# A change to a kernel

A Trainium2 kernel in raw Bass. Each change is traced through the code before it is run; then its result is given, and at the end why.

## The inputs

The reference program's inputs, by name, type and shape:

~~~text
L0_attn_inputs: float32 [8, 2048, 512]
L0_attn_W_rkv: float32 [512, 1536]
L0_attn_b_rkv: float32 [1536]
L0_attn_W_o: float32 [512, 512]
L0_attn_b_o: float32 [512]
L0_attn_nu_log: float32 [512]
L0_attn_gamma_log: float32 [512]
L0_ffn_W_r: float32 [512, 512]
L0_ffn_W_k: float32 [512, 512]
L0_ffn_W_v: float32 [512, 512]
L0_ffn_mu_r: float32 [512]
L0_ffn_mu_k: float32 [512]
~~~

## The kernel

This version passes the check below. Parts that the changes do not touch are left out, as marked.

~~~python
import math
from contextlib import ExitStack
import concourse.bass as bass
from concourse import mybir
F32 = mybir.dt.float32
F32R = mybir.dt.float32r
ALU = mybir.AluOpType
ACT = mybir.ActivationFunctionType
P = 128
H = 512
NC = H // P
TB = 512
NT = TB // P
HALF = TB // 2
HT = NT // 2
NH = 2
EPS_LN = 1e-5
EPS_DEN = 1e-6
class Step:
    def __init__(self, per_batch, s=None, batch=None, j=0, blocks=0):
        self.per_batch, self.batch, self.blocks = per_batch, batch, blocks
        self.s = s if batch is None else j
    def back(self, n):
        return Step(self.per_batch, self.s - n if self.batch is None else None, self.batch, self.s - n, self.blocks)
    def exists(self):
        return self.batch is not None or 0 <= self.s < self.blocks
    def first_of_batch(self):
        return self.s % self.per_batch == 0
    def first(self):
        return self.batch is None and self.s == 0
    def last(self):
        return self.batch is None and self.s == self.blocks - 1
    def in_finale(self):
        return self.batch is None and self.s >= self.blocks - 2
    def block(self):
        return self.s if self.batch is None else self.batch * self.per_batch + self.s
    def count(self, per_step, n):
        if self.batch is None:
            v = per_step * self.s + n
            return v if v > 0 else None
        return self.batch * (per_step * self.per_batch) + (per_step * self.s + n)
def wait(eng, sem, value):
    if value is not None:
        eng.wait_ge(sem, value)
OTHERS = [("WO", 0, 4), ("T", 0, 4), ("K", 0, 4), ("R", 0, 2), ("V", 0, 2), ("R", 2, 2), ("V", 2, 2)]
SLOTS = [(name, first + i) for name, first, n in OTHERS for i in range(n)]
NBANK = 4
WARM = 10
KEY, VALUE, GATE = range(3)
ORDER = (KEY, GATE, VALUE)
FINALE = [(name, back, first + i, bank + i) for name, back, first, n, bank in [
    ("WO", 1, 0, 4, 0), ("T", 1, 0, 4, 0), ("K", 1, 0, 4, 0), ("WO", 0, 0, 4, 4), ("R", 1, 0, 2, 0), ("V", 1, 0, 2, 2),
    ("T", 0, 0, 4, 4), ("R", 1, 2, 2, 0), ("V", 1, 2, 2, 2), ("K", 0, 0, 4, 4), ("R", 0, 0, 4, 0), ("V", 0, 0, 4, 4)]
    for i in range(n)]
def slot_of(name, index):
    return SLOTS.index((name, index))
def finale_of(s, name, index):
    back = s.blocks - 1 - s.s
    return [n for n, use in enumerate(FINALE) if use[:3] == (name, back, index)][0]
def program(nc, xT, x, w_rkv, w_o, w_r, w_k, w_v, b_rkv, b_o, nu_log, gamma_log, mu_r, mu_k, out, seq):
    tokens = x.shape[0]
    blocks = tokens // TB
    per_batch = seq // TB
    batches = blocks // per_batch
    assert len(SLOTS) % NBANK == 0 and (3 * NC) % NBANK == 0 and per_batch % 2 == 0
    x_rows = x.rearrange("(n p) h -> n p h", p=P)
    out_rows = out.rearrange("(n p) h -> n p h", p=P)
    with ExitStack() as ctx:
        def sb(name, shape, dt=F32):
            return ctx.enter_context(nc.sbuf_tensor(name, shape, dt))
        def sem(name):
            return ctx.enter_context(nc.semaphore(name))
        def split(name, shape):
            hi = sb(name + "_hi", shape, F32R)
            value = sb(name + "_f", shape, F32)
            size = 4 * math.prod(shape[1:])
            lo = nc.alloc_sbuf_tensor_at(name + "_lo", shape, F32R, offset=nc.sbuf_base - size)
            return hi, lo, value
        wrkv_at = math.ceil(nc.sbuf_base / P) * P
        wrkv_hi, wrkv_lo, wrkv_f = split("wrkv", [P, NC, 3, NC, P])
        wo_hi, wo_lo, wo_f = split("wo", [P, NC, H])
        wr_hi, wr_lo, wr_f = split("wr", [P, NC, H])
        wk_hi, wk_lo, wk_f = split("wk", [P, NC, H])
        wv_hi, wv_lo, wv_f = split("wv", [P, NC, H])
        x_hi, x_lo, x_f = split("x", [P, NC, TB])
        att_hi_at = nc.sbuf_base
        att_hi, att_lo, att_f = split("att", [P, NC, TB])
        xk_hi, xk_lo, xk_f = split("xk", [P, NC, TB])
        ka_hi, ka_lo, ka_f = xk_hi, xk_lo, xk_f
        xr_hi, xr_lo, xr_f = split("xr", [P, NC, HALF])
        half_size = 4 * NC * HALF
        xr_last_hi = nc.alloc_sbuf_tensor_at("xr_last_hi", [P, NC, HALF], F32R, offset=wrkv_at)
        xr_last_lo = nc.alloc_sbuf_tensor_at("xr_last_lo", [P, NC, HALF], F32R, offset=wrkv_at + half_size)
        xr_last_f = nc.alloc_sbuf_tensor_at("xr_last_f", [P, NC, HALF], F32, offset=wrkv_at + half_size)
        z_last = nc.alloc_sbuf_tensor_at("z_last", [P, NC, TB], F32, offset=att_hi_at)
        y = sb("y", [P, HT, H])
        z = sb("z", [P, NT, H])
        t = sb("t", [P, HT, H])
        gate = sb("gate", [P, 2, TB])
        key = sb("key", [P, 2, TB])
        kv = sb("kv", [P, TB])
        u2 = sb("u2", [P, TB])
        zT = sb("zT", [P, NC, TB + 1])
        bo = sb("bo", [P, H])
        ident = sb("ident", [P, P])
        carry = sb("carry", [P, 2, NC])
        b_sb = sb("b_sb", [P, 3, NC])
        vecs = sb("vecs", [P, 4, NC])
        neg_br = sb("neg_br", [P, NC])
        nu = sb("nu", [P, NC])
        lam = sb("lam", [P, NC])
        ngsum = sb("ngsum", [P, NC])
        gamma = sb("gamma", [P, NC])
        om_mu = sb("om_mu", [P, 2, NC])
        half_pow = sb("half_pow", [P, HT])
        eps_ln = sb("eps_ln", [P, HT])
        held = sb("held", [P, 1])
        st = sb("st", [P, 2, NT, 6])
        mv = sb("mv", [P, 2, NT, 2])
        ve = sb("ve", [P, 2, NT])
        rstd = sb("rstd", [P, 2, NT])
        shift = sb("shift", [P, 2, NT])
        zero = sb("zero", [P, NC, 1])
        bankA = [ctx.enter_context(nc.psum_tensor(f"bankA{i}", [P, TB], F32)) for i in range(NBANK)]
        bankB = [ctx.enter_context(nc.psum_tensor(f"bankB{i}", [P, 512], F32)) for i in range(NBANK)]
        def psum_of(s, name, index):
            if s.in_finale():
                bank = FINALE[finale_of(s, name, index)][3]
                return bankB[bank] if bank < NBANK else bankA[bank - NBANK]
            return bankB[slot_of(name, index) % NBANK]
        def inputs(s):
            return (xk_hi, xk_lo, xk_f) if s.first() else (x_hi, x_lo, x_f)
        def mixed_gate(s, half):
            return (xr_last_hi, xr_last_lo, xr_last_f) if s.last() and half else (xr_hi, xr_lo, xr_f)
        def mixed(s):
            return (x_hi, x_lo, x_f) if s.last() else (xk_hi, xk_lo, xk_f)
        def gate_rows(s, tile):
            return att_f[:, tile] if s.last() else t[:, tile % HT]
        def z_rows(s, tile):
            return z_last[:, :, tile * P:(tile + 1) * P] if s.last() else z[:, tile]
        def result_rows(s, tile):
            return att_f[:, tile] if s.last() else z[:, tile]
        def like_z(s, rows):
            return rows.rearrange("p (c n) -> p c n", c=NC) if s.last() else rows
        wA_loaded = [sem(f"wA_loaded{i}") for i in range(6)]
        wA_hi_made = [sem(f"wA_hi_made{i}") for i in range(6)]
        wA_lo_made = [sem(f"wA_lo_made{c}") for c in range(NC)]
        w_loaded = [sem(f"w_loaded{i}") for i in range(4)]
        w_hi_made = [sem(f"w_hi_made{i}") for i in range(4)]
        w_lo_made = [sem(f"w_lo_made{i}") for i in range(4)]
# ... lines 151 to 156 left out
        s_col0 = sem("previous_column")
        k_ready, v_ready, r_ready = sem("k_ready"), sem("v_ready"), sem("r_ready")
        last_gated, last_sum, last_stats = sem("last_gated"), sem("last_sum"), sem("last_stats")
        last_mean, last_var, last_rstd, last_out = sem("last_mean"), sem("last_var"), sem("last_rstd"), sem("last_out")
        ready = {n: sem(n + "_ready") for n in ("WO", "T", "R", "K", "V")}
        x_first = [sem(f"x_first{c}") for c in range(NC)]
        x_loaded = [sem(f"x_loaded{c}") for c in range(NC)]
        y_loaded = [sem(f"y_loaded{i}") for i in range(HT)]
# ... lines 165 to 188 left out
        def bank_free(eng, s, name, index):
            if s.in_finale():
                n = finale_of(s, name, index)
                bank = FINALE[n][3]
                users = [use for use in FINALE[:n] if use[3] == bank]
                if users:
                    what, back, i, _ = users[-1]
                    wait(eng, taken[what], Step(per_batch, s=blocks - 1 - back, blocks=blocks).count(NT, i + 1))
                elif bank < NBANK:
                    what, i = SLOTS[len(SLOTS) - NBANK + bank]
                    wait(eng, taken[what], Step(per_batch, s=blocks - 3, blocks=blocks).count(NT, i + 1))
                else:
                    group = 2 * NBANK + bank - NBANK
                    wait(eng, (key_exp, gate_exp, kv_made)[group % 3], s.count(NC, group // 3 + 1))
                return
            n = slot_of(name, index) - NBANK
            what, i = SLOTS[n % len(SLOTS)]
            wait(eng, taken[what], (s if n >= 0 else s.back(1)).count(NT, i + 1))
        pieces = [(0, slice(which, which + 1)) for which in ORDER] + [(c, slice(0, 3)) for c in range(1, NC)]
        w_A = [(wrkv_hi[:, c, n], wrkv_lo[:, c, n], wrkv_f[:, c, n], w_rkv[:, c, n]) for c, n in pieces]
        w_rest = [(wo_hi[:], wo_lo[:], wo_f[:], w_o), (wr_hi[:], wr_lo[:], wr_f[:], w_r),
                  (wk_hi[:], wk_lo[:], wk_f[:], w_k), (wv_hi[:], wv_lo[:], wv_f[:], w_v)]
        W_WO, W_R, W_K, W_V = range(4)
        GATE_SCALE = 0.5
        def steps(eng, first_block, step, finale):
            first_block(Step(per_batch, s=0, blocks=blocks))
            for s in range(1, per_batch - 1):
                step(Step(per_batch, s=s, blocks=blocks))
            with eng.Fori(1, batches) as batch:
                for j in range(-1, per_batch - 1):
                    step(Step(per_batch, batch=batch, j=j, blocks=blocks))
            finale(Step(per_batch, s=blocks - 1, blocks=blocks))
        block = ctx.enter_context(nc.Block())
        @block.sync
        def _(sp):
            def load(piece, loaded):
                _, _, value, source = piece
                sp.dma_start(value, source).then_inc(loaded, 16)
            def load_first(s):
                _, _, value = inputs(s)
                sp.dma_start(value[:, 0], xT[0, :, 0]).then_inc(x_first[0], 16)
                for c in range(1, NC):
                    sp.dma_start(value[:, c], xT[0, :, c]).then_inc(x_first[c], 16)
                load(w_A[1], wA_loaded[1])
                load(w_A[2], wA_loaded[2])
                for i in range(3, len(w_A)):
                    load(w_A[i], wA_loaded[i])
            def load_weight(i):
                if i == W_WO:
                    sp.dma_start(bo[:], b_o).then_inc(s_bo, 16)
                load(w_rest[i], w_loaded[i])
            def store(s, half):
                for tile in range(HT * half, HT * half + HT):
                    if not s.last() or tile < NT - 1:
                        sp.wait_ge(out_made, s.count(NT, tile + 1))
                    else:
                        sp.wait_ge(last_out, 1)
                    sp.dma_start(out_rows[s.block() * NT + tile], result_rows(s, tile)).then_inc(stored[tile], 16)
            def load_rows(s, half):
                for i in range(HT):
                    tile = HT * half + i
                    wait(sp, sum_begun, s.count(NT, tile - 1))
                    sp.dma_start(y[:, i], x_rows[s.block() * NT + tile]).then_inc(y_loaded[i], 16)
            def load_xT(s):
                if s.s != 1 or s.batch is not None:
                    sp.wait_ge(v_ready, s.back(1).count(NC, NC))
                for c in range(NC):
                    sp.dma_start(x_f[:, c], xT[s.block(), :, c]).then_inc(x_loaded[c], 16)
            def first_block(s):
                load_first(s)
                load_weight(W_WO)
                load_xT(s.back(-1))
                load_weight(W_K)
                load_rows(s, 0)
                load_weight(W_R)
                load_weight(W_V)
            def step(s):
                s1, s2 = s.back(1), s.back(2)
                load_rows(s1, 1)
                if s2.exists():
                    store(s2, 1)
                load_rows(s, 0)
                load_xT(s.back(-1))
                store(s1, 0)
# ... lines 273 to 280 left out
                store(s, 0)
                store(s, 1)
            steps(sp, first_block, step, finale)
            for tile in range(NT):
                sp.wait_ge(stored[tile], 16 * blocks)
        @block.gpsimd
        def _(pool):
            pool.memset(zT[:, :, 0:1], 0.0).then_inc(s_col0, 1)
            pool.memset(zero[:], 0.0).then_inc(s_const, 1)
            pool.memset(half_pow[:], -0.5).then_inc(s_const, 1)
            pool.memset(eps_ln[:], EPS_LN).then_inc(s_const, 1)
            pool.memset(ident[:], 0.0).then_inc(s_id, 1)
            pool.wait_ge(s_id, 1)
            pool.affine_select(out=ident[:], in_=ident[:], compare_op=ALU.not_equal, fill=1.0,
                               base=0, pattern=[[-1, P]], channel_multiplier=1).then_inc(s_id, 1)
            def weight_A_low(c, place):
                which = ORDER[place]
                pool.wait_ge(wA_hi_made[place if c == 0 else 2 + c], 1)
                pool.tensor_tensor(wrkv_lo[:, c, which], wrkv_f[:, c, which], wrkv_hi[:, c, which], ALU.subtract)\
                    .then_inc(wA_lo_made[c], 1)
            def weight_low(i, c):
                hi, lo, value, _ = w_rest[i]
                pool.wait_ge(w_hi_made[i], 1)
                pool.tensor_tensor(lo[:, c], value[:, c], hi[:, c], ALU.subtract).then_inc(w_lo_made[i], 1)
            def x_low(s, c):
                pool.wait_ge(x_hi_made, s.count(NC, c + 1))
                hi, lo, value = inputs(s)
                pool.tensor_tensor(lo[:, c], value[:, c], hi[:, c], ALU.subtract).then_inc(x_lo_made, 1)
            def att(s, c):
                pool.wait_ge(num_made, s.count(NC, c + 1))
                pool.wait_ge(rec_made, s.count(NC, c + 1))
                pool.tensor_tensor(att_f[:, c], att_f[:, c], gate[:, c % 2], ALU.mult).then_inc(att_made, 1)
            def att_low(s, c):
                pool.wait_ge(att_hi_made, s.count(NC, c + 1))
                pool.tensor_tensor(att_lo[:, c], att_f[:, c], att_hi[:, c], ALU.subtract).then_inc(att_lo_made, 1)
            def inverse_std(s, which, half):
                tiles = slice(HT * half, HT * half + HT)
                n = HT
                pool.wait_ge(ln_mean[which], s.count(NT, HT * half + HT))
                pool.tensor_tensor(ve[:, which, tiles], mv[:, which, tiles, 1], eps_ln[:, 0:n], ALU.add)\
                    .then_inc(ln_var[which], 1)
                pool.tensor_tensor(shift[:, which, tiles], zero[:, 0:n, 0], mv[:, which, tiles, 0], ALU.subtract)\
                    .then_inc(ln_negated[which], 1)
                pool.wait_ge(ln_var[which], s.count(NH, half + 1))
                pool.tensor_tensor(rstd[:, which, tiles], ve[:, which, tiles], half_pow[:, 0:n], ALU.pow)\
                    .then_inc(ln_rstd[which], 1)
                pool.wait_ge(ln_negated[which], s.count(NH, half + 1))
                pool.wait_ge(ln_rstd[which], s.count(NH, half + 1))
                pool.tensor_tensor(shift[:, which, tiles], shift[:, which, tiles], rstd[:, which, tiles], ALU.mult)\
                    .then_inc(ln_shift[which], 1)
            def mixed_keys_low(s):
                for c in range(NC):
                    pool.wait_ge(xk_hi_made, s.count(NC, c + 1))
                    hi, lo, value = mixed(s)
                    pool.tensor_tensor(lo[:, c], value[:, c], hi[:, c], ALU.subtract).then_inc(xk_lo_made, 1)
            def mixed_gate_low(s, half):
                pool.wait_ge(xr_hi_made, s.count(NH, half + 1))
                hi, lo, value = mixed_gate(s, half)
                pool.tensor_tensor(lo[:], value[:], hi[:], ALU.subtract).then_inc(xr_lo_made, 1)
            def tile_factors(s, tile):
                one = slice(tile, tile + 1)
# ... lines 342 to 345 left out
                pool.wait_ge(ln_var[1], s.count(NH, tile + 1))
                pool.tensor_tensor(rstd[:, 1, one], ve[:, 1, one], half_pow[:, 0:1], ALU.pow).then_inc(ln_rstd[1], 1)
                pool.wait_ge(ln_negated[1], s.count(NH, tile + 1))
                pool.wait_ge(ln_rstd[1], s.count(NH, tile + 1))
                pool.tensor_tensor(shift[:, 1, one], shift[:, 1, one], rstd[:, 1, one], ALU.mult).then_inc(ln_shift[1], 1)
            def last_factor(s):
                tile = NT - 1
                pool.wait_ge(last_var, 1)
                pool.tensor_tensor(rstd[:, 1, tile:NT], ve[:, 1, tile:NT], half_pow[:, 0:1], ALU.pow)\
                    .then_inc(last_rstd, 1)
            def tile_residual(s, tile):
                pool.wait_ge(o_made, s.count(NT, tile + 1))
                pool.tensor_tensor(like_z(s, result_rows(s, tile)), like_z(s, gate_rows(s, tile)), z_rows(s, tile),
                                   ALU.add).then_inc(y2_made, 1)
            def residual(s, half):
                for tile in range(HT * half, HT * half + HT):
                    tile_residual(s, tile)
            def first_block(s):
                for c in range(1, NC):
                    for place in range(3):
                        weight_A_low(c, place)
                att(s, 0)
                for c in range(NC):
                    weight_low(W_WO, c)
                att(s, 1)
                att_low(s, 0)
                for c in range(NC):
                    x_low(s.back(-1), c)
                att(s, 2)
                att_low(s, 1)
                att_low(s, 2)
                att(s, 3)
                att_low(s, 3)
            def step(s):
                s1, s2 = s.back(1), s.back(2)
                if s2.exists():
                    residual(s2, 1)
                    inverse_std(s2, 1, 1)
                inverse_std(s1, 0, 0)
                inverse_std(s1, 0, 1)
                if s1.first():
                    for c in range(NC):
                        weight_low(W_R, c)
                att(s, 0)
                if s1.first():
                    for c in range(NC):
                        weight_low(W_K, c)
                mixed_keys_low(s1)
                att(s, 1)
                att_low(s, 0)
                mixed_gate_low(s1, 0)
                att(s, 2)
                mixed_gate_low(s1, 1)
                if s1.first():
                    for c in range(NC):
                        weight_low(W_V, c)
                att_low(s, 1)
                residual(s1, 0)
                att_low(s, 2)
                inverse_std(s1, 1, 0)
                att(s, 3)
                att_low(s, 3)
# ... lines 408 to 439 left out
        def _(act):
            def x_high(s, c):
                if s.first():
                    act.wait_ge(x_first[c], 16)
                else:
                    act.wait_ge(x_loaded[c], s.count(16, 0))
                if s.batch is None and s.s == 1 and c == 0:
                    act.wait_ge(columns_written, WARM)
                if s.batch is not None or s.s > 1:
                    act.wait_ge(v_ready, s.back(1).count(NC, NC))
                hi, _, value = inputs(s)
                act.activation(hi[:, c], value[:, c], ACT.Copy).then_inc(x_hi_made, 1)
            def load_constants():
                _, _, value, source = w_A[0]
                act.dma_start(value, source).then_inc(wA_loaded[0], 16)
                act.dma_start(b_sb[:], b_rkv).then_inc(s_small, 16)
                for i, v in enumerate((nu_log, gamma_log, mu_r, mu_k)):
                    act.dma_start(vecs[:, i], v).then_inc(s_small, 16)
            def weight_A_high(i):
                hi, _, value, _ = w_A[i]
                act.wait_ge(wA_loaded[i], 16)
                act.activation(hi, value, ACT.Copy).then_inc(wA_hi_made[i], 1)
            def weight_high(i):
                hi, _, value, _ = w_rest[i]
                act.wait_ge(w_loaded[i], 16)
                if i == W_V:
                    act.activation(value, value, ACT.Copy, scale=GATE_SCALE).then_inc(wv_halved, 1)
                    act.wait_ge(wv_halved, 1)
                act.activation(hi, value, ACT.Copy).then_inc(w_hi_made[i], 1)
            def decay():
                act.wait_ge(s_small, 80)
                act.activation(nu[:], vecs[:, 0], ACT.Exp).then_inc(s_actc, 1)
                act.wait_ge(s_actc, 1)
                act.activation(lam[:], nu[:], ACT.Exp, scale=-1.0).then_inc(s_actc, 1)
            def gamma_exp():
                act.wait_ge(s_dvec, 1)
                act.activation(gamma[:], ngsum[:], ACT.Exp).then_inc(s_actc, 1)
            def exp_key(s, c):
                act.wait_ge(k_ready, s.count(NC, c + 1))
                if s.first() and c == 0:
                    act.wait_ge(s_small, 80)
                wait(act, scale_made, s.count(NC, c - 1))
                act.activation(key[:, c % 2], bankA[(3 * c) % NBANK][:], ACT.Exp, bias=b_sb[:, 0, c:c + 1])\
                    .then_inc(key_exp, 1)
            def exp_gate(s, c):
                act.wait_ge(r_ready, s.count(NC, c + 1))
                if s.first() and c == 0:
                    act.wait_ge(s_dvec, 3)
                wait(act, att_made, s.count(NC, c - 1))
                act.activation(gate[:, c % 2], bankA[(3 * c + 1) % NBANK][:], ACT.Exp, bias=neg_br[:, c:c + 1],
                               scale=-1.0).then_inc(gate_exp, 1)
                act.wait_ge(gate_exp, s.count(NC, c + 1))
                act.activation(gate[:, c % 2], gate[:, c % 2], ACT.Copy, bias=1.0).then_inc(gate_plus1, 1)
            def att_high(s, c):
                act.wait_ge(att_made, s.count(NC, c + 1))
                act.activation(att_hi[:, c], att_f[:, c], ACT.Copy).then_inc(att_hi_made, 1)
            def copy_zT(s):
                act.wait_ge(s_col0, s.count(1, 1))
                for c in range(NC):
                    act.wait_ge(ready["T"], s.count(NT, c + 1))
                    act.activation(zT[:, c, 1:TB + 1], psum_of(s, "T", c)[:], ACT.Copy).then_inc(zT_copied, 1)
            def previous_keys(s):
                if s.last() or s.first():
                    act.wait_ge(v_ready, s.count(NC, NC))
                else:
                    wait(act, ready["V"], s.count(NT, 0))
                _, _, value = mixed(s)
# ... lines 507 to 510 left out
            def previous_gate(s, half):
                act.wait_ge(zT_copied, s.count(NC, NC))
                if not (s.last() and half):
                    wait(act, ready["R"], s.count(NT, HT * half))
                _, _, value = mixed_gate(s, half)
                for c in range(NC):
                    act.activation(value[:, c], zT[:, c, HALF * half:HALF * half + HALF], ACT.Copy,
                                   scale=om_mu[:, 0, c:c + 1]).then_inc(xr_scaled, 1)
            def normalise_sum(s, half):
                act.wait_ge(ln_shift[0], s.count(NH, half + 1))
                for tile in range(HT * half, HT * half + HT):
                    if not s.last():
                        wait(act, stored[tile], s.back(1).count(16, 16))
                    act.activation(z_rows(s, tile), like_z(s, psum_of(s, "WO", tile)[:]), ACT.Identity,
                                   bias=shift[:, 0, tile:tile + 1], scale=rstd[:, 0, tile:tile + 1]).then_inc(z_made, 1)
            def tile_normalise(s, tile):
                act.wait_ge(ln_shift[1], s.count(NH, tile + 1))
                act.activation(result_rows(s, tile), result_rows(s, tile), ACT.Identity,
                               bias=shift[:, 1, tile:tile + 1], scale=rstd[:, 1, tile:tile + 1]).then_inc(out_made, 1)
            def normalise_result(s, half):
                act.wait_ge(ln_shift[1], s.count(NH, half + 1))
                for tile in range(HT * half, HT * half + HT):
                    act.activation(result_rows(s, tile), result_rows(s, tile), ACT.Identity,
                                   bias=shift[:, 1, tile:tile + 1], scale=rstd[:, 1, tile:tile + 1])\
                        .then_inc(out_made, 1)
            def mixed_keys_high(s):
                hi, _, value = mixed(s)
                for c in range(NC):
                    act.wait_ge(xk_made, s.count(NC, c + 1))
                    act.activation(hi[:, c], value[:, c], ACT.Copy).then_inc(xk_hi_made, 1)
            def mixed_gate_high(s, half):
                act.wait_ge(xr_made, s.count(NH * NC, NC * half + NC))
                hi, _, value = mixed_gate(s, half)
                act.activation(hi[:], value[:], ACT.Copy).then_inc(xr_hi_made, 1)
            def last_column(s):
                act.wait_ge(xk_made, s.count(NC, NC))
                act.wait_ge(xr_made, s.count(NH * NC, NH * NC))
                if s.back(-1).first_of_batch():
                    act.activation(zT[:, :, 0:1], zero[:], ACT.Copy).then_inc(s_col0, 1)
                else:
                    act.activation(zT[:, :, 0:1], zT[:, :, TB:TB + 1], ACT.Copy).then_inc(s_col0, 1)
            def tanh(s, half):
                for tile in range(HT * half, HT * half + HT):
                    act.wait_ge(ready["R"], s.count(NT, tile + 1))
                    if s.last():
                        act.wait_ge(ready["WO"], s.count(NT, NT))
                    else:
                        wait(act, y2_made, s.count(NT, tile - 1))
                    act.activation(gate_rows(s, tile), psum_of(s, "R", tile)[:], ACT.Tanh, scale=0.5)\
                        .then_inc(tanh_made, 1)
            def key_square(s, d):
                if s.last():
                    wait(act, ready["V"], s.back(1).count(NT, NT))
                    act.wait_ge(ready["K"], s.count(NT, d + 1))
                else:
                    act.wait_ge(ready["K"], s.count(NT, NT))
                act.activation(ka_f[:, d], psum_of(s, "K", d)[:], ACT.Relu).then_inc(relu_made, 1)
# ... lines 568 to 571 left out
            def first_block(s):
                load_constants()
                weight_A_high(0)
                for c in range(NC):
                    x_high(s, c)
                weight_A_high(1)
                weight_A_high(2)
                decay()
                weight_A_high(3)
                gamma_exp()
                weight_A_high(4)
                weight_A_high(5)
                exp_key(s, 0)
                exp_key(s, 1)
                exp_gate(s, 0)
                weight_high(W_WO)
                exp_gate(s, 1)
                exp_key(s, 2)
                exp_gate(s, 2)
                att_high(s, 0)
                weight_high(W_K)
                exp_key(s, 3)
                exp_gate(s, 3)
                for c in range(NC):
                    x_high(s.back(-1), c)
                att_high(s, 1)
                att_high(s, 2)
                weight_high(W_R)
                weight_high(W_V)
                att_high(s, 3)
            def step(s):
                s1, s2 = s.back(1), s.back(2)
                exp_key(s, 0)
                exp_key(s, 1)
                exp_gate(s, 0)
                if s2.exists():
                    normalise_result(s2, 1)
                normalise_sum(s1, 0)
                normalise_sum(s1, 1)
                exp_gate(s, 1)
                copy_zT(s1)
                previous_keys(s1)
                mixed_keys_high(s1)
                exp_key(s, 2)
                exp_gate(s, 2)
                previous_gate(s1, 0)
                mixed_gate_high(s1, 0)
                att_high(s, 0)
                exp_key(s, 3)
                key_square(s1, 0)
                key_square(s1, 1)
                key_square(s1, 2)
                key_square(s1, 3)
                previous_gate(s1, 1)
                exp_gate(s, 3)
                mixed_gate_high(s1, 1)
                tanh(s1, 0)
                att_high(s, 1)
                att_high(s, 2)
                for c in range(NC):
                    x_high(s.back(-1), c)
                last_column(s1)
                tanh(s1, 1)
                normalise_result(s1, 0)
                att_high(s, 3)
# ... lines 637 to 674 left out
                mixed_gate_high(s, 0)
                normalise_result(s1, 1)
                key_square(s, 0)
                key_square(s, 1)
                tanh(s, 0)
                previous_gate(s, 1)
                key_square(s, 2)
                mixed_gate_high(s, 1)
                key_square(s, 3)
                tanh(s, 1)
                for tile in range(NT - 1):
                    tile_normalise(s, tile)
            steps(act, first_block, step, finale)
        @block.vector
        def _(dve):
            def weight_A_low(c, place):
                which = ORDER[place]
                dve.wait_ge(wA_hi_made[place if c == 0 else 2 + c], 1)
                dve.tensor_tensor(wrkv_lo[:, c, which], wrkv_f[:, c, which], wrkv_hi[:, c, which], ALU.subtract)\
                    .then_inc(wA_lo_made[c], 1)
            def x_low(s, c):
                dve.wait_ge(x_hi_made, s.count(NC, c + 1))
                hi, lo, value = inputs(s)
                dve.tensor_tensor(lo[:, c], value[:, c], hi[:, c], ALU.subtract)\
                    .then_inc(x_first_lo if s.first() else x_lo_made, 1)
            def zero_operand():
                dve.memset(x_hi[:, 0].bitcast(F32), 0.0).then_inc(zeroed, 1)
            def constants():
                dve.wait_ge(s_small, 80)
                dve.tensor_tensor(ngsum[:], vecs[:, 0], vecs[:, 1], ALU.add).then_inc(s_dvec, 1)
                dve.tensor_scalar(neg_br[:], b_sb[:, 2], -1.0, None, ALU.mult).then_inc(s_dvec, 1)
                dve.tensor_scalar(om_mu[:], vecs[:, 2:4], -1.0, 1.0, ALU.mult, ALU.add).then_inc(s_dvec, 1)
            def gamma_minus1():
                dve.wait_ge(s_actc, 3)
                dve.tensor_scalar(gamma[:], gamma[:], -1.0, None, ALU.add).then_inc(s_dvec, 1)
                dve.wait_ge(s_dvec, 4)
            def state(s, which, c):
                return 0.0 if s.first_of_batch() else carry[:, which, c:c + 1]
            def denominator(s, c):
                lam_c = lam[:, c:c + 1].to_broadcast([P, TB])
                dve.wait_ge(key_exp, s.count(NC, c + 1))
                wait(dve, u2_saved, s.count(NC, c))
                wait(dve, den_made, s.count(NC, c))
                dve.tensor_tensor_scan(u2[:], lam_c, key[:, c % 2], state(s, 1, c), ALU.mult, ALU.add)\
                    .then_inc(u2_scanned, 1)
                dve.wait_ge(v_ready, s.count(NC, c + 1))
                wait(dve, num_made, s.count(NC, c))
                dve.scalar_tensor_tensor(out=kv[:], in0=bankA[(3 * c + 2) % NBANK][:], scalar=b_sb[:, 1, c:c + 1],
                                         in1=key[:, c % 2], op0=ALU.add, op1=ALU.mult).then_inc(kv_made, 1)
                dve.wait_ge(u2_scanned, s.count(NC, c + 1))
                dve.tensor_copy(carry[:, 1, c:c + 1], u2[:, TB - 1:TB]).then_inc(u2_saved, 1)
                dve.wait_ge(kv_made, s.count(NC, c + 1))
                dve.scalar_tensor_tensor(out=key[:, c % 2], in0=key[:, c % 2], scalar=gamma[:, c:c + 1], in1=u2[:],
                                         op0=ALU.mult, op1=ALU.add).then_inc(den_made, 1)
                dve.wait_ge(den_made, s.count(NC, c + 1))
                dve.wait_ge(gate_plus1, s.count(NC, c + 1))
                dve.scalar_tensor_tensor(out=gate[:, c % 2], in0=key[:, c % 2], scalar=EPS_DEN, in1=gate[:, c % 2],
                                         op0=ALU.add, op1=ALU.mult).then_inc(scale_made, 1)
                dve.wait_ge(scale_made, s.count(NC, c + 1))
                dve.reciprocal(gate[:, c % 2], gate[:, c % 2]).then_inc(rec_made, 1)
            def numerator(s, c):
                lam_c = lam[:, c:c + 1].to_broadcast([P, TB])
                wait(dve, ready["WO"], s.back(1).count(NT, NT))
                dve.wait_ge(kv_made, s.count(NC, c + 1))
                wait(dve, u1_saved, s.count(NC, c))
                dve.tensor_tensor_scan(att_f[:, c], lam_c, kv[:], state(s, 0, c), ALU.mult, ALU.add)\
                    .then_inc(u1_scanned, 1)
                dve.wait_ge(u1_scanned, s.count(NC, c + 1))
                dve.tensor_copy(carry[:, 0, c:c + 1], att_f[:, c, TB - 1:TB]).then_inc(u1_saved, 1)
                dve.wait_ge(u1_saved, s.count(NC, c + 1))
                dve.scalar_tensor_tensor(out=att_f[:, c], in0=kv[:], scalar=gamma[:, c:c + 1], in1=att_f[:, c],
                                         op0=ALU.mult, op1=ALU.add).then_inc(num_made, 1)
            def statistics(s, which, half, rows, made):
                tiles = range(HT * half, HT * half + HT)
                for tile in tiles:
                    dve.wait_ge(made, s.count(NT, tile + 1))
                    dve.bn_stats(st[:, which, tile], rows(s, tile)).then_inc(ln_stats[which], 1)
                dve.wait_ge(ln_stats[which], s.count(NT, tiles.stop))
                dve.memset(held[:], 0.0)
                for tile in tiles:
                    dve.bn_aggr(mv[:, which, tile], st[:, which, tile]).then_inc(ln_mean[which], 1)
            def begin_sum(s, half):
                for tile in range(HT * half, HT * half + HT):
                    dve.wait_ge(y_loaded[tile % HT], s.count(32, 16 * (tile // HT) + 16))
                    if s.first() and tile == 0:
                        dve.wait_ge(s_bo, 16)
                    bank_free(dve, s, "WO", tile)
                    if s.first():
                        dve.wait_ge(columns_written, WARM)
                    dve.tensor_tensor(psum_of(s, "WO", tile)[:], y[:, tile % HT], bo[:], ALU.add).then_inc(sum_begun, 1)
            def sum_rows(s, tile):
                return psum_of(s, "WO", tile)[:]
            def mix_keys(s):
                _, _, value = mixed(s)
                for c in range(NC):
                    dve.wait_ge(xk_scaled, s.count(NC, c + 1))
                    dve.scalar_tensor_tensor(out=value[:, c], in0=zT[:, c, 1:TB + 1], scalar=vecs[:, 3, c:c + 1],
                                             in1=value[:, c], op0=ALU.mult, op1=ALU.add).then_inc(xk_made, 1)
            def mix_gate(s, half):
                _, _, value = mixed_gate(s, half)
                for c in range(NC):
                    dve.wait_ge(xr_scaled, s.count(NH * NC, NC * half + c + 1))
                    dve.scalar_tensor_tensor(out=value[:, c], in0=zT[:, c, HALF * half + 1:HALF * half + HALF + 1],
                                             scalar=vecs[:, 2, c:c + 1], in1=value[:, c], op0=ALU.mult, op1=ALU.add)\
                        .then_inc(xr_made, 1)
            def key_low(s, d):
                dve.wait_ge(sq_made, s.count(NT, d + 1))
                dve.tensor_tensor(ka_lo[:, d], ka_f[:, d], ka_hi[:, d], ALU.subtract).then_inc(ka_lo_made, 1)
            def last_rows(s):
# ... lines 784 to 795 left out
                dve.wait_ge(last_mean, 1)
                dve.tensor_scalar(ve[:, 1, tile:NT], mv[:, 1, tile:NT, 1], EPS_LN, None, ALU.add).then_inc(last_var, 1)
                dve.wait_ge(last_rstd, 1)
                dve.tensor_scalar(rows, rows, mv[:, 1, tile, 0:1], rstd[:, 1, tile:NT], ALU.subtract, ALU.mult)\
                    .then_inc(last_out, 1)
            def tile_gated(s, tile):
                rows = gate_rows(s, tile)
                dve.wait_ge(ready["V"], s.count(NT, tile + 1))
                dve.wait_ge(tanh_made, s.count(NT, tile + 1))
                dve.scalar_tensor_tensor(out=rows, in0=rows, scalar=1.0, in1=psum_of(s, "V", tile)[:],
                                         op0=ALU.add, op1=ALU.mult).then_inc(o_made, 1)
            def tile_statistics(s, tile):
                dve.wait_ge(y2_made, s.count(NT, tile + 1))
                dve.bn_stats(st[:, 1, tile], result_rows(s, tile)).then_inc(ln_stats[1], 1)
                dve.wait_ge(ln_stats[1], s.count(NT, tile + 1))
                dve.bn_aggr(mv[:, 1, tile], st[:, 1, tile]).then_inc(ln_mean[1], 1)
            def gated_values(s, half):
                for tile in range(HT * half, HT * half + HT):
                    dve.wait_ge(ready["V"], s.count(NT, tile + 1))
                    dve.wait_ge(tanh_made, s.count(NT, tile + 1))
                    rows = gate_rows(s, tile)
                    dve.scalar_tensor_tensor(out=rows, in0=rows, scalar=1.0, in1=psum_of(s, "V", tile)[:],
                                             op0=ALU.add, op1=ALU.mult).then_inc(o_made, 1)
            def first_block(s):
                zero_operand()
                weight_A_low(0, 0)
                for c in range(NC):
                    x_low(s, c)
                weight_A_low(0, 1)
                weight_A_low(0, 2)
                constants()
                gamma_minus1()
                denominator(s, 0)
                numerator(s, 0)
                denominator(s, 1)
                numerator(s, 1)
                denominator(s, 2)
                numerator(s, 2)
                denominator(s, 3)
                numerator(s, 3)
            def step(s):
                s1, s2 = s.back(1), s.back(2)
                if s2.exists():
                    gated_values(s2, 1)
                begin_sum(s1, 0)
                begin_sum(s1, 1)
                denominator(s, 0)
                if s2.exists():
                    statistics(s2, 1, 1, result_rows, y2_made)
                statistics(s1, 0, 0, sum_rows, ready["WO"])
                statistics(s1, 0, 1, sum_rows, ready["WO"])
                numerator(s, 0)
                denominator(s, 1)
                mix_keys(s1)
                mix_gate(s1, 0)
                numerator(s, 1)
                denominator(s, 2)
                key_low(s1, 0)
                numerator(s, 2)
                key_low(s1, 1)
                key_low(s1, 2)
                key_low(s1, 3)
                mix_gate(s1, 1)
                denominator(s, 3)
                gated_values(s1, 0)
                statistics(s1, 1, 0, result_rows, y2_made)
                for c in range(NC):
                    x_low(s.back(-1), c)
                numerator(s, 3)
# ... lines 865 to 902 left out
                tile_gated(s, 0)
                tile_statistics(s, 0)
                tile_gated(s, 1)
                tile_statistics(s, 1)
                tile_gated(s, 2)
                tile_statistics(s, 2)
                last_rows(s)
            steps(dve, first_block, step, finale)
        @block.tensor
        def _(pe):
            def project(s, c, place):
                which = ORDER[place]
                n = 3 * c + place
                m = n - NBANK
                of = s if m >= 0 else s.back(1)
                m %= 3 * NC
                wait(pe, (key_exp, gate_exp, kv_made)[m % 3], of.count(NC, m // 3 + 1))
                bank = bankA[n % NBANK]
                hi, lo, _ = inputs(s)
                if s.first():
                    pe.wait_ge(wA_lo_made[c], place + 1)
                for h in range(NC):
                    if n == 0 and s.first():
                        pe.wait_ge(x_first_lo, h + 1)
                    elif n == 0:
                        pe.wait_ge(x_lo_made, s.count(NC, h + 1 - NC))
                    w_hi, w_lo = wrkv_hi[:, c, which, h], wrkv_lo[:, c, which, h]
                    pe.matmul(bank[:], w_hi, hi[:, h], start=(h == 0), stop=False)
                    pe.matmul(bank[:], w_hi, lo[:, h], start=False, stop=False)
                    last = pe.matmul(bank[:], w_lo, hi[:, h], start=False, stop=(h == NC - 1))
                last.then_inc((k_ready, v_ready, r_ready)[which], 1)
            def write_columns():
                pe.wait_ge(zeroed, 1)
                for i in range(WARM):
                    pe.matmul(bankB[i % NBANK][:], x_hi[:, 0, 0:P], x_hi[:, 0], start=True, stop=True)\
                        .then_inc(columns_written, 1)
            def rows_product(s, name, index, a_hi, a_lo, tokens_at, w_hi, w_lo, begun=False):
                bank = psum_of(s, name, index)
                for c in range(NC):
                    hi, lo = a_hi[:, c, tokens_at:tokens_at + P], a_lo[:, c, tokens_at:tokens_at + P]
                    pe.matmul(bank[:], hi, w_hi[:, c], start=(c == 0 and not begun), stop=False, skip_group_check=begun)
                    pe.matmul(bank[:], hi, w_lo[:, c], start=False, stop=False, skip_group_check=begun)
                    last = pe.matmul(bank[:], lo, w_hi[:, c], start=False, stop=(c == NC - 1), skip_group_check=begun)
                last.then_inc(ready[name], 1)
            def attention_out(s, half):
                for tile in range(HT * half, HT * half + HT):
                    pe.wait_ge(sum_begun, s.count(NT, tile + 1))
                    if tile == 0:
                        pe.wait_ge(att_lo_made, s.count(NC, NC))
                    if s.first():
                        pe.wait_ge(w_lo_made[W_WO], NC)
                    rows_product(s, "WO", tile, att_hi, att_lo, tile * P, wo_hi, wo_lo, begun=True)
            def transposes(s):
                pe.wait_ge(z_made, s.count(NT, NT))
                if s.first():
                    pe.wait_ge(s_id, 2)
                for c in range(NC):
                    bank_free(pe, s, "T", c)
                    for tile in range(NT):
                        rows = z_last[:, c, tile * P:(tile + 1) * P] if s.last() else z[:, tile, c * P:(c + 1) * P]
                        last = pe.transpose(psum_of(s, "T", c)[:, tile * P:(tile + 1) * P], rows, ident[:])
                    last.then_inc(ready["T"], 1)
            def receptance(s, half):
                hi, lo, _ = mixed_gate(s, half)
                for i in range(HT):
                    bank_free(pe, s, "R", HT * half + i)
                    pe.wait_ge(xr_lo_made, s.count(NH, half + 1))
                    if s.first():
                        pe.wait_ge(w_lo_made[W_R], NC)
                    rows_product(s, "R", HT * half + i, hi, lo, i * P, wr_hi, wr_lo)
            def keys(s):
                if s.first():
                    pe.wait_ge(w_lo_made[W_K], NC)
                for d in range(NC):
                    bank_free(pe, s, "K", d)
                    bank, cols = psum_of(s, "K", d), slice(d * P, (d + 1) * P)
                    hi, lo, _ = mixed(s)
                    for c in range(NC):
                        if d == 0:
                            pe.wait_ge(xk_lo_made, s.count(NC, c + 1))
                        pe.matmul(bank[:], wk_hi[:, c, cols], hi[:, c], start=(c == 0), stop=False)
                        pe.matmul(bank[:], wk_hi[:, c, cols], lo[:, c], start=False, stop=False)
                        last = pe.matmul(bank[:], wk_lo[:, c, cols], hi[:, c], start=False, stop=(c == NC - 1))
                    last.then_inc(ready["K"], 1)
            def values(s, half):
                for i in range(HT):
                    tile = HT * half + i
                    bank_free(pe, s, "V", tile)
                    pe.wait_ge(ka_lo_made, s.count(NT, NT))
                    if s.first():
                        pe.wait_ge(w_lo_made[W_V], NC)
                    rows_product(s, "V", tile, ka_hi, ka_lo, tile * P, wv_hi, wv_lo)
            def first_block(s):
                write_columns()
                for c in range(NC):
                    for place in range(3):
                        project(s, c, place)
            def step(s):
                s1 = s.back(1)
                project(s, 0, 0)
                project(s, 0, 1)
                project(s, 0, 2)
                project(s, 1, 0)
                attention_out(s1, 0)
                attention_out(s1, 1)
                project(s, 1, 1)
                project(s, 1, 2)
                project(s, 2, 0)
                transposes(s1)
                project(s, 2, 1)
                project(s, 2, 2)
                project(s, 3, 0)
                keys(s1)
                project(s, 3, 1)
                receptance(s1, 0)
                project(s, 3, 2)
                values(s1, 0)
                receptance(s1, 1)
                values(s1, 1)
# ... lines 1022 to 1052 left out
def kernel(**inputs):
    import numpy as np
    import concourse.bacc as bacc
    from concourse.bass_utils import run_bass_kernel_spmd
    x = np.asarray(inputs["L0_attn_inputs"])
    B, L, Hx = x.shape
    tokens = B * L
# ... lines 1060 to 1062 left out
    def by_input(m):
        return np.asarray(m).reshape(NC, P, H).transpose(1, 0, 2)
    def by_channel(v):
        return np.asarray(v).reshape(NC, P).T
# ... lines 1067 to 1081 left out
    for name, a in arrays.items():
        a = np.ascontiguousarray(a)
        sent[f"in_{name}"] = a
        aps.append(nc.dram_tensor(f"in_{name}", a.shape, mybir.dt.from_np(a.dtype), kind="ExternalInput").ap())
    out = nc.dram_tensor("out", (tokens, Hx), F32, kind="ExternalOutput").ap()
# ... lines 1087 to 1090 left out
~~~

## The check

Each version is built for the chip and then run in the instruction-level simulator with its race detector on. The run must end, and the outputs must be finite and agree with the reference within bounds. A version can fail by a data race, a semaphore race, a deadlock, NaN or inf, wrong values, a read of memory that it has not written, or a refusal by the build. The simulator fills memory that was never written with NaN and refuses most reads of bytes that still belong to an earlier tile. The race detector takes semaphore waits and drains, with what follows from them, as order. Queue order serves between TensorE's matmuls and transposes, except in the row-tile case below; on another engine it does not order a compute instruction's write after an earlier compute instruction's read, whatever the distance. It also counts as data races, when nothing orders them, two engines on one PSUM bank and 32-partition quadrant, reads included; two matmuls from different row tiles of one tiling mode into one bank and quadrant; and two Pool instructions in which different Q7 cores both read or both write the same 16 partitions, the cores being counted from each operand's start partition. A wait on an engine's compute instruction covers its earlier compute instructions. Most reads of SBUF or PSUM bytes last written under another tensor's name are refused, padding included.

## Change 1, to the kernel above

~~~diff
--- before.py
+++ after.py
@@ -28,6 +28,8 @@
         return self.s % self.per_batch == 0
     def first(self):
         return self.batch is None and self.s == 0
+    def second(self):
+        return self.batch is None and self.s == 1
     def last(self):
         return self.batch is None and self.s == self.blocks - 1
     def in_finale(self):
@@ -45,7 +47,8 @@
 OTHERS = [("WO", 0, 4), ("T", 0, 4), ("K", 0, 4), ("R", 0, 2), ("V", 0, 2), ("R", 2, 2), ("V", 2, 2)]
 SLOTS = [(name, first + i) for name, first, n in OTHERS for i in range(n)]
 NBANK = 4
-WARM = 10
+EXACT = (0, 3)
+WARM = 7
 KEY, VALUE, GATE = range(3)
 ORDER = (KEY, GATE, VALUE)
 FINALE = [(name, back, first + i, bank + i) for name, back, first, n, bank in [
@@ -94,7 +97,9 @@
         xr_last_f = nc.alloc_sbuf_tensor_at("xr_last_f", [P, NC, HALF], F32, offset=wrkv_at + half_size)
         z_last = nc.alloc_sbuf_tensor_at("z_last", [P, NC, TB], F32, offset=att_hi_at)
         y = sb("y", [P, HT, H])
+        z_at = nc.sbuf_base
         z = sb("z", [P, NT, H])
+        x_first_low = nc.alloc_sbuf_tensor_at("x_first_low", [P, NC, TB], F32R, offset=z_at)
         t = sb("t", [P, HT, H])
         gate = sb("gate", [P, 2, TB])
         key = sb("key", [P, 2, TB])
@@ -129,7 +134,7 @@
                 return bankB[bank] if bank < NBANK else bankA[bank - NBANK]
             return bankB[slot_of(name, index) % NBANK]
         def inputs(s):
-            return (xk_hi, xk_lo, xk_f) if s.first() else (x_hi, x_lo, x_f)
+            return (xk_hi, x_first_low, xk_f) if s.first() else (x_hi, x_lo, x_f)
         def mixed_gate(s, half):
             return (xr_last_hi, xr_last_lo, xr_last_f) if s.last() and half else (xr_hi, xr_lo, xr_f)
         def mixed(s):
@@ -296,6 +301,8 @@
             def weight_A_low(c, place):
                 which = ORDER[place]
                 pool.wait_ge(wA_hi_made[place if c == 0 else 2 + c], 1)
+                if c in EXACT:
+                    pool.wait_ge((k_ready, v_ready, r_ready)[which], c + 1)
                 pool.tensor_tensor(wrkv_lo[:, c, which], wrkv_f[:, c, which], wrkv_hi[:, c, which], ALU.subtract)\
                     .then_inc(wA_lo_made[c], 1)
             def weight_low(i, c):
@@ -690,6 +697,8 @@
             def weight_A_low(c, place):
                 which = ORDER[place]
                 dve.wait_ge(wA_hi_made[place if c == 0 else 2 + c], 1)
+                if c in EXACT:
+                    dve.wait_ge((k_ready, v_ready, r_ready)[which], c + 1)
                 dve.tensor_tensor(wrkv_lo[:, c, which], wrkv_f[:, c, which], wrkv_hi[:, c, which], ALU.subtract)\
                     .then_inc(wA_lo_made[c], 1)
             def x_low(s, c):
@@ -918,18 +927,25 @@
                 m %= 3 * NC
                 wait(pe, (key_exp, gate_exp, kv_made)[m % 3], of.count(NC, m // 3 + 1))
                 bank = bankA[n % NBANK]
-                hi, lo, _ = inputs(s)
-                if s.first():
+                hi, lo, value = inputs(s)
+                if s.first() and c in EXACT:
+                    pe.wait_ge(wA_loaded[place if c == 0 else 2 + c], 16)
+                elif s.first() or s.second() and c in EXACT:
                     pe.wait_ge(wA_lo_made[c], place + 1)
                 for h in range(NC):
-                    if n == 0 and s.first():
+                    w_hi, w_lo, w_f = wrkv_hi[:, c, which, h], wrkv_lo[:, c, which, h], wrkv_f[:, c, which, h]
+                    if s.first() and n == 0:
+                        pe.wait_ge(x_first[h], 16)
+                    elif s.first() and c not in EXACT and place == 0:
                         pe.wait_ge(x_first_lo, h + 1)
                     elif n == 0:
                         pe.wait_ge(x_lo_made, s.count(NC, h + 1 - NC))
-                    w_hi, w_lo = wrkv_hi[:, c, which, h], wrkv_lo[:, c, which, h]
-                    pe.matmul(bank[:], w_hi, hi[:, h], start=(h == 0), stop=False)
-                    pe.matmul(bank[:], w_hi, lo[:, h], start=False, stop=False)
-                    last = pe.matmul(bank[:], w_lo, hi[:, h], start=False, stop=(h == NC - 1))
+                    if s.first() and c in EXACT:
+                        last = pe.matmul(bank[:], w_f, value[:, h], start=(h == 0), stop=(h == NC - 1))
+                    else:
+                        pe.matmul(bank[:], w_hi, hi[:, h], start=(h == 0), stop=False)
+                        pe.matmul(bank[:], w_hi, lo[:, h], start=False, stop=False)
+                        last = pe.matmul(bank[:], w_lo, hi[:, h], start=False, stop=(h == NC - 1))
                 last.then_inc((k_ready, v_ready, r_ready)[which], 1)
             def write_columns():
                 pe.wait_ge(zeroed, 1)
~~~

### Trace

1. The hunks, in the diff's order.
   - `second()` is added to `Step`.
   - `EXACT = (0, 3)` is added, and `WARM` goes from 10 to 7.
   - `x_first_low`, F32R [P, NC, TB], is laid over `z` at `z_at`.
   - `inputs(s)` returns `x_first_low` as the low part for block 0.
   - Pool's `weight_A_low` gets a wait on k/v/r_ready >= c + 1 for c in EXACT.
   - Vector's `weight_A_low` gets the same wait.
   - `project` uses `w_f` and `value` (F32) for c in EXACT in block 0, waiting on `wA_loaded` and `x_first`. The low-part waits move to c = 1 in block 0 and to `second()`.

2. `WARM = 7`. `write_columns` issues i = 0..6 on banks `i % 4` = 0,1,2,3,0,1,2, so every bankB is still written. The other users wait for `columns_written` >= WARM, which is 7 and is reached. No wait is left with the literal 10 in the printed lines. This closes.

3. Does `x_first_low` fit, and who writes it? It needs 4 * 4 * 512 = 8192 bytes per partition. `z` is [P, 4, 512] F32, also 8192 bytes, so the overlay is exact and adds no space. The writer is Vector's `x_low` in block 0, through `inputs(s)`, and it increments `x_first_lo`. The readers are `project` for c = 1 and 2, where n = 3 waits `x_first_lo` >= h + 1, up to 4. The n = 4..8 matmuls come later on TensorE's queue, behind that wait.

4. Does ACT's first `z` write overtake those reads? `normalise_sum` of block 0 waits `ln_shift[0]`, made by Pool after `ln_mean[0]`, made by Vector after `ready["WO"]`. That increment comes from TensorE after all of block 0's projections, and a wait covers earlier instructions of the same engine. The overlay is ordered.

5. Are the F32 operands intact when read? `lo` shares the bytes of `value` through `offset=nc.sbuf_base - size`. For xk_f, block 0 no longer writes `xk_lo`, so `value[:, h]` keeps the DMA's bytes. TensorE waits `x_first[h]` >= 16 at n = 0 for h = 0..3, and these waits serve n = 1, 2, 9, 10 and 11 as well. For wrkv_f, `wA_loaded[place if c == 0 else 2 + c]` gives indices 0, 1, 2 for c = 0 and 5 for c = 3, matching `pieces`. The low write over those bytes follows k/r/v_ready. With ORDER = (KEY, GATE, VALUE) = (0, 2, 1), `(k_ready, v_ready, r_ready)[which]` picks k, r, v for places 0, 1, 2, the semaphore that `project` increments. Both matmul operands are F32 in SBUF, with 128 stationary columns and 512 moving columns, so one output fills one bank. Flags are start at h = 0 and stop at h = 3. This closes.

6. Does the new wait on Vector block the start? Its queue is `zero_operand`, `weight_A_low(0, 0)`, four `x_low`, `weight_A_low(0, 1)`, `weight_A_low(0, 2)`. The first needs k_ready >= 1, from n = 0. That needs `zeroed`, `wA_loaded[0]` and `x_first`, none of which lies behind this wait. For n = 1 and 2, the bank wait is `of.count(4, 4)` at s = -1, which is 0 and gives None. So r_ready and v_ready reach 1 and Vector proceeds.

7. Bank waits of `project` in block 0, with m = n - 4:
   - n = 3: none.
   - n = 4: key_exp >= 1.
   - n = 5: gate_exp >= 1.
   - n = 6: kv_made >= 1.
   - n = 7: key_exp >= 2.
   - n = 8: gate_exp >= 2.
   - n = 9: kv_made >= 2.
   - n = 10: key_exp >= 3.
   - n = 11: gate_exp >= 3.

8. Pool's queue in `first_block` is `weight_A_low(c, place)` for c = 1, 2, 3 and places 0..2, and only then `att(s, 0)`. For c = 1 and 2 there is no new wait, so `wA_lo_made[1]` and `[2]` reach 3. For c = 3 Pool waits k_ready >= 4 (n = 9), then r_ready >= 4 (n = 10), then v_ready >= 4 (n = 11). Does any of those projections need something that Pool issues later?

9. For n = 9, kv_made >= 2 comes from Vector's `denominator(s, 1)`. That needs v_ready >= 2 (n = 5), the previous `num_made` >= 1 and `key_exp` >= 2. `numerator(s, 0)` has no Pool input. So n = 9 runs and k_ready = 4.

10. For n = 10, key_exp >= 3 is `exp_key(s, 2)` on ACT, with `scale_made` >= 1 from `denominator(s, 0)`. ACT reaches it after `exp_gate(s, 1)`, whose `att_made` wait is count(4, 0), which is None. n = 10 runs and r_ready = 4. Two of Pool's three waits pass.

11. For n = 11, gate_exp >= 3 is needed. `gate_exp` rises once per `exp_gate`, since the second activation increments `gate_plus1`, so the third increment is `exp_gate(s, 2)`. Before it stands `wait(act, att_made, s.count(NC, c - 1))`, which at s = 0 and c = 2 gives 1. The only printed producer of `att_made` is Pool's `att`, and `att(s, 0)` is queued behind `weight_A_low(3, 2)`.

12. The circle is therefore complete. Pool's `weight_A_low(3, 2)` waits v_ready >= 4. TensorE's n = 11 waits gate_exp >= 3. ACT's `exp_gate(s, 2)` waits att_made >= 1. Pool's `att(s, 0)` stands behind the first. Can another instruction pass it? The Trainium skill's PSUM page calls the ScalarE, VectorE and GpSimd queues strict FIFO, and a semaphore wait holds that engine's program. Nothing passes. Before the change, Pool waited only on `wA_hi_made[5]`, made by ACT early, so `att(s, 0)` was reachable.

13. Remaining place: `s.first() or s.second() and c in EXACT` parses as intended. Block 1 waits `wA_lo_made[c]` >= place + 1, which would be right if the run came that far. The omitted lines (finale, kernel and others) cannot feed block 0's `att_made`, since the printed `first_block` functions fix the order.

14. Weighing: no race or illegal operand is found before n = 11. The circle in block 0 depends only on fixed counts, so it holds on every schedule. The forecast is a hang in the first block, with TensorE stopped before its twelfth projection.

Verdict before the run: it deadlocks (chance of passing: 2 in 100).

### Result

The version deadlocked.

~~~text
DeadlockException: Deadlock detected!
simulate(): machine quiescent with 12 timeline(s) still parked — deadlock:
  Core 0: ACT waits for PL, PL waits for PE, PE waits for ACT.
  The program has branches, so an instruction said to be still to come may never run.
  Core 0: ACT is stuck at I-1269 (Activation, kernel.py:496): att_made (Sem188) is 0 and must be >= 1. PL I-523 (TensorTensor, kernel.py:319) would add 1, but comes 2 instructions after I-520, where PL is stuck; 31 more instructions would add to it.
  Core 0: PL is stuck at I-520 (TensorTensor, kernel.py:306): v_ready (Sem137) is 3 and must be >= 4. PE I-4349 (Matmult, kernel.py:944) would add 1, but comes 4 instructions after I-4345, where PE is stuck; 28 more instructions would add to it.
  Core 0: PE is stuck at I-4345 (EventSemaphore, just before kernel.py:944): gate_exp (Sem177) is 2 and must be >=
~~~

## Trying a fix

Step 12 found it: PL at I-520 is `weight_A_low(3, 2)` with v_ready 3 of 4, PE at I-4345 has gate_exp 2, ACT at I-1269 has att_made 0. The PE line is cut after ">=". Pool's `att(s, 0)` must precede c = 3's low parts.

~~~diff
--- before.py
+++ after.py
@@ -369,8 +369,10 @@
                     tile_residual(s, tile)
             def first_block(s):
-                for c in range(1, NC):
+                for c in range(1, NC - 1):
                     for place in range(3):
                         weight_A_low(c, place)
                 att(s, 0)
+                for place in range(3):
+                    weight_A_low(NC - 1, place)
                 for c in range(NC):
                     weight_low(W_WO, c)
~~~

`att(s, 0)` needs only `num_made` and `rec_made` of column 0, so att_made reaches 1, `exp_gate(s, 2)` runs, and n = 11 brings v_ready to 4. Only then does Pool need that count; `att(s, 1)` is first needed by `exp_gate(s, 3)`, after n = 11's inputs. Block 1 still waits `wA_lo_made[3]`, and counts and space stay unchanged. The remaining risk is a second fault beyond block 0, such as in left-out lines. Chance of passing: 84 in 100.

The patched version passed the check.

The run confirms that the patch cures the circle in the simulator; the version was not run on a chip. All of change 1 stays. "must precede c = 3's low parts" is too broad: only `weight_A_low(3, 2)` had to follow `att(s, 0)`, since n = 9 and n = 10 need no `att`. Pool's `weight_low(W_WO, c)` and `att(s, 1)` now stand behind v_ready >= 4; placed after `att_low(s, 3)`, the three `weight_A_low` calls would stand in front of neither.

## Why change 1 failed

The rule that decides the case comes from the code and the message: an engine parked on a wait does not reach the increments queued behind it. The Trainium skill's PSUM page agrees, calling the Pool queue strict FIFO.

Before the change, the same Pool calls waited only on `wA_hi_made`, which ACT makes without help from Pool.

A chip would likely hang too (not run): the skill's page on hangs lists unsatisfiable semaphore waits as a cause.

The trace in hindsight. The trace's forecast was right, by the real cause. Steps 8, 11 and 12 decided it, and they hold.

One clause of step 1 is false: the low-part waits of block 0 stand at c = 1 and c = 2, not at c = 1 alone, since `c not in EXACT` holds for both (`x_first_lo` is waited for at n = 3 and n = 6). The slip does not touch the circle.

The first result settles that Pool got past k_ready >= 4 and r_ready >= 4, as steps 9 and 10 claimed. The patched version's pass bears out the overlay and the F32 operands under this check. The finding did not rest on left-out lines.

To carry over. When a change adds a wait on another engine's progress, list what the waiting engine issues after the wait and check whether the other engine needs any of it, directly or through the engines in between, before it can make the awaited increment.
